# A change to a kernel

A Trainium2 kernel in Tile. Each change is traced through the code before it is run; then its result is given, and at the end why.

## The inputs

From the reference program:

~~~python
kernel_name = 'mk_sandwich_d1_jaxref_r4_2899e7'
_drawn_inputs = setup_inputs
def setup_inputs(seed: int=0):
    np.random.seed(seed)
    _w = jnp.asarray
    def _L0_attn_setup():
        import jax, jax.numpy as jnp
        import numpy as np
        B, S, DIM, HD = (64, 200, 256, 128)
        BASE = 10000.0
        def _rope(t, cos, sin):
            tr = t[..., 0::2]
            ti = t[..., 1::2]
            rr = tr * cos - ti * sin
            ri = tr * sin + ti * cos
            return jnp.stack([rr, ri], axis=-1).reshape(t.shape)
        key = jax.random.key(seed)
        ks = jax.random.split(key, 5)
        x = jax.random.normal(ks[0], (B, S, DIM), jnp.float32)
        si = DIM ** (-0.5)
        so = HD ** (-0.5)
        wq = jax.random.normal(ks[1], (HD, DIM), jnp.float32) * si
        wk = jax.random.normal(ks[2], (HD, DIM), jnp.float32) * si
        wv = jax.random.normal(ks[3], (HD, DIM), jnp.float32) * si
        wo = jax.random.normal(ks[4], (DIM, HD), jnp.float32) * so
        return {'x': x, 'wq': wq, 'wk': wk, 'wv': wv, 'wo': wo}
    _L0_attn_in = _L0_attn_setup()
    def _L0_ffn_setup():
        import jax, jax.numpy as jnp
        import numpy as np
        EPS = 1e-09
        RMS_EPS = 1e-06
        TOP_K = 2
        LOOPS = 2
        def _rmsnorm(x, w):
            var = jnp.mean(x * x, axis=-1, keepdims=True)
            return x * jax.lax.rsqrt(var + RMS_EPS) * w
        def _swiglu(x, w1, w3, w2):
            h = jax.nn.silu(x @ w1) * (x @ w3)
            return h @ w2
        key = jax.random.key(seed)
        ks = jax.random.split(key, 5)
        B, S, D, F, E = (4, 512, 256, 512, 8)
        z = jax.random.normal(ks[0], (B, S, D), dtype=jnp.float32)
        norm_w = jnp.ones((D,), dtype=jnp.float32)
        router_w = jax.random.normal(ks[1], (D, E), dtype=jnp.float32) * 0.02
        w1 = jax.random.normal(ks[2], (E, D, F), dtype=jnp.float32) * 0.02
        w3 = jax.random.normal(ks[3], (E, D, F), dtype=jnp.float32) * 0.02
        w2 = jax.random.normal(ks[4], (E, F, D), dtype=jnp.float32) * 0.02
        return {'z': z, 'norm_w': norm_w, 'router_w': router_w, 'w1': w1, 'w3': w3, 'w2': w2}
    _L0_ffn_in = _L0_ffn_setup()
    _d = {'L0_attn_x': _L0_attn_in['x'], 'L0_attn_wq': _L0_attn_in['wq'], 'L0_attn_wk': _L0_attn_in['wk'], 'L0_attn_wv': _L0_attn_in['wv'], 'L0_attn_wo': _L0_attn_in['wo'], 'L0_ffn_norm_w': _L0_ffn_in['norm_w'], 'L0_ffn_router_w': _L0_ffn_in['router_w'], 'L0_ffn_w1': _L0_ffn_in['w1'], 'L0_ffn_w3': _L0_ffn_in['w3'], 'L0_ffn_w2': _L0_ffn_in['w2']}
    _x0 = _d['L0_attn_x']
    _d['L0_attn_x'] = jax.random.normal(jax.random.fold_in(jax.random.key(seed), 1), (2, 2048, 256), dtype=_x0.dtype)
    del _x0
    return _d
def setup_inputs(seed=0):
    import zlib
    import numpy as np
    out = dict(_drawn_inputs(seed))
    spreads = {'L0_ffn_norm_w': (1.0, 0.6)}
    factors = {'L0_ffn_router_w': 4.253, 'L0_ffn_w1': 3.705, 'L0_ffn_w3': 3.655, 'L0_ffn_w2': 3.656}
    for name, (base, spread) in spreads.items():
        noise = np.random.default_rng([zlib.crc32(name.encode()), seed]).standard_normal(out[name].shape)
        drawn = base * np.exp(spread * noise) if base else spread * noise
        out[name] = jnp.asarray(drawn.astype(out[name].dtype))
    for name, factor in factors.items():
        out[name] = (out[name] * factor).astype(out[name].dtype)
    return out
~~~

## The kernel

This version passes the check below. Lines that stand in the diff are not repeated here, as marked.

~~~python
import math
from contextlib import ExitStack
import concourse.bass as bass
import concourse.tile as tile
from concourse import mybir
from concourse._compat import with_exitstack
from concourse.masks import make_identity
F32 = mybir.dt.float32
I32 = mybir.dt.int32
AF = mybir.ActivationFunctionType
ALU = mybir.AluOpType
AX = mybir.AxisListType
PSUM = bass.MemoryType.PSUM
DRAM = bass.MemoryType.DRAM
P = 128
G = 4
LN_EPS = 1e-5
RMS_EPS = 1e-6
TOPK_EPS = 1e-9
LOOPS = 2
TOP_K = 2
@with_exitstack
def attn_moe_kernel(
    ctx: ExitStack,
    tc: tile.TileContext,
    x: bass.AP,
    wq: bass.AP,
    wk: bass.AP,
    wv: bass.AP,
    wo: bass.AP,
    norm_w: bass.AP,
    router_w: bass.AP,
    w1: bass.AP,
    w3: bass.AP,
    w2: bass.AP,
    cos: bass.AP,
    sin: bass.AP,
    out: bass.AP,
):
    nc = tc.nc
    B, S, D = x.shape
    HD = wq.shape[0]
    E, _, F = w1.shape
    ND = D // P
    NF = F // P
    TB = G * P
    NT = S // P
    NBS = S // TB
    NB = B * NBS
# ... lines 50 to 55 stand in the diff
    left = dict(side="left")
    right = dict(side="right")
    const = ctx.enter_context(tc.tile_pool(name="const", bufs=1, **left))
    wpool = ctx.enter_context(tc.tile_pool(name="experts", bufs=1, **left))
    small = ctx.enter_context(tc.tile_pool(name="small", bufs=4, **left))
    dram = ctx.enter_context(tc.tile_pool(name="scratch", bufs=1, space=DRAM))
    big = ctx.enter_context(tc.tile_pool(name="big", bufs=2, **right))
    x1d = [
# ... lines 64 to 87 stand in the diff
        nc.vector.memset(order[:, e, :], float(E - e))
    ones = const.tile([P, P], F32, name="ones")
    nc.vector.memset(ones, 1.0)
    before = const.tile([P, P], F32, name="before")
    nc.gpsimd.affine_select(
        out=before,
        in_=ones,
        pattern=[[1, P]],
        compare_op=ALU.is_gt,
        fill=0.0,
        base=0,
        channel_multiplier=-1,
    )
# ... lines 101 to 112 stand in the diff
    def rsqrt(dst, src, eps):
        n = dst.shape[1]
# ... lines 115 to 124 stand in the diff
        rsqrt(rstd[:, :n], mv[:, :n, 1], LN_EPS)
        return mv, rstd
    def ln_apply(dst, src, mv, rstd, t):
        nc.vector.tensor_scalar(
            dst, src, mv[:, t, 0:1], rstd[:, t : t + 1], ALU.subtract, ALU.mult
        )
    def load_expert(e):
        a = ND * F
        nc.sync.dma_start(
            out=wall[:, e, :a].rearrange("p (c f) -> p c f", c=ND),
            in_=w1[e].rearrange("(c p) f -> p c f", p=P),
        )
        nc.sync.dma_start(
            out=wall[:, e, a : 2 * a].rearrange("p (c f) -> p c f", c=ND),
            in_=w3[e].rearrange("(c p) f -> p c f", p=P),
        )
        nc.sync.dma_start(
            out=wall[:, e, 2 * a :].rearrange("p (c d) -> p c d", c=NF),
            in_=w2[e].rearrange("(c p) d -> p c d", p=P),
        )
    class Turn:
# ... lines 146 to 168 stand in the diff
                        in1=router[0][:, e, :],
                        op0=ALU.mult,
                        op1=ALU.add,
                        scale=1.0,
# ... lines 173 to 182 stand in the diff
            oh = rpool.tile([P, E, NT], F32, tag=f"{tag}_oh", name=f"{tag}_oh")
            km = rpool.tile([P, 1, NT], F32, tag="km", name="km")
            nc.vector.tensor_reduce(m[:, 0, :], s.rearrange("p e t -> p t e"), AX.X, ALU.max)
            nc.vector.tensor_tensor(oh, s, m.to_broadcast(full), ALU.is_equal)
            nc.vector.tensor_mul(oh, oh, order)
            nc.vector.tensor_reduce(km[:, 0, :], oh.rearrange("p e t -> p t e"), AX.X, ALU.max)
            nc.vector.tensor_tensor(oh, oh, km.to_broadcast(full), ALU.is_equal)
            return m, oh
        def route(self, pool, tag):
            full = [P, E, NT]
            by_t = "p e t -> p t e"
            s = rpool.tile(full, F32, tag="sco", name="sco")
            m = rpool.tile([P, 1, NT], F32, tag="lgm", name="lgm")
            nc.vector.tensor_reduce(m[:, 0, :], self.lg.rearrange(by_t), AX.X, ALU.max)
            nc.vector.tensor_tensor(s, self.lg, m.to_broadcast(full), ALU.subtract)
            nc.scalar.activation(s, s, AF.Exp)
            nc.vector.tensor_reduce(m[:, 0, :], s.rearrange(by_t), AX.X, ALU.add)
            nc.vector.reciprocal(m, m)
            nc.vector.tensor_tensor(s, s, m.to_broadcast(full), ALU.mult)
            m1, oh1 = self.first_of_largest(s, "t1")
            s2 = rpool.tile(full, F32, tag="sco2", name="sco2")
            nc.vector.scalar_tensor_tensor(s2, oh1, -2.0, s, ALU.mult, ALU.add)
            m2, oh2 = self.first_of_largest(s2, "t2")
            den = rpool.tile([P, 1, NT], F32, tag="den", name="den")
# ... lines 207 to 226 stand in the diff
            nc.vector.tensor_tensor(
                posf, cum.rearrange("p e t -> p (e t)"), pc[:, 1, :], ALU.subtract
            )
            first = rpool.tile([P, E], F32, tag="first", name="first")
            num = rpool.tile([P, E, 1], F32, tag="num", name="num")
# ... lines 232 to 244 stand in the diff
            nc.vector.scalar_tensor_tensor(
                off[:, :, 0], off[:, :, 0], float(P), first, ALU.mult, ALU.subtract
            )
            nc.vector.tensor_tensor(pos, pos, off.to_broadcast(full), ALU.add)
            nc.vector.tensor_tensor(posf, posf, pc[:, 0, :], ALU.add)
            self.rows = []
            for k, oh in enumerate((oh1, oh2)):
                nc.vector.tensor_mul(oh, oh, pos)
                pf = rpool.tile([P, NT], F32, tag="pf", name="pf")
                nc.vector.tensor_reduce(pf, oh.rearrange(by_t), AX.X, ALU.add)
# ... lines 255 to 297 stand in the diff
                ln_apply(z[:, t, :], z[:, t, :], mv, rstd, t)
# ... lines 299 to 305 stand in the diff
    with tc.tile_pool(name="proj1", bufs=1, **right) as p1, tc.tile_pool(
        name="proj", bufs=2, **right
# ... lines 308 to 315 stand in the diff
            nc.scalar.dma_start(out=t, in_=w)
            wn.append(t)
        won = p1.tile([P, ND, HD], F32, name="won")
# ... lines 319 to 325 stand in the diff
        cs = p1.tile([P, NT, HD // 2], F32, name="cs")
        sn = p1.tile([P, NT, HD // 2], F32, name="sn")
        nc.scalar.dma_start(out=cs, in_=cos)
        nc.scalar.dma_start(out=sn, in_=sin)
        load_x(1)
        nc.scalar.dma_start(
            out=nw, in_=norm_w.rearrange("(o d) -> o d", o=1).to_broadcast([P, D])
# ... lines 333 to 356 stand in the diff
            hT = pp.tile([P, ND, TB], F32, tag="hT", name="hT")
            for c in range(ND):
                tp = ps_t.tile([P, G, P], F32, tag="tp", name="tp_h")
                for t in range(G):
                    nc.tensor.transpose(tp[:, t, :], h[:, t, c * P : (c + 1) * P], ident)
                nc.scalar.copy(hT[:, c, :].rearrange("p (t s) -> p t s", t=G), tp)
# ... lines 363 to 369 stand in the diff
                        lhsT=hT[:, c, t * P : (t + 1) * P],
                        rhs=wqkvT[:, c, :],
                        start=(c == 0),
                        stop=(c == ND - 1),
                    )
                nc.scalar.copy(vn[b][:, ti, :], pm[:, 2 * HD :])
                tc_ = pp.tile([P, 2, HD // 2, 2], F32, tag="rc", name="rc")
                ts_ = pp.tile([P, 2, HD // 2, 2], F32, tag="rs", name="rs")
                src = pm[:, : 2 * HD].rearrange("p (j f i) -> p j f i", j=2, i=2)
                shape = [P, 2, HD // 2, 2]
                nc.vector.tensor_tensor(
                    tc_, src, cs[:, ti, None, :, None].to_broadcast(shape), ALU.mult
                )
                nc.vector.tensor_tensor(
                    ts_, src, sn[:, ti, None, :, None].to_broadcast(shape), ALU.mult
                )
                dst = qk[:, t].rearrange("p j (f i) -> p j f i", i=2)
                nc.gpsimd.tensor_tensor(
                    dst[:, :, :, 0], tc_[:, :, :, 0], ts_[:, :, :, 1], ALU.subtract
                )
                nc.gpsimd.tensor_tensor(
                    dst[:, :, :, 1], tc_[:, :, :, 1], ts_[:, :, :, 0], ALU.add
                )
            return qk
        def transpose_qk(n, qk):
            b, g = divmod(n, NBS)
            for j in range(2):
                tp = ps_t.tile([P, G, P], F32, tag="tp", name="tp_qk")
                for t in range(G):
                    nc.tensor.transpose(tp[:, t, :], qk[:, t, j, :], ident)
                nc.any.tensor_copy(
                    qkT[b][:, j, g * TB : (g + 1) * TB].rearrange("p (t s) -> p t s", t=G), tp
                )
        waiting = None
        for n in range(NB):
            qk = project(n)
            if waiting is not None:
                transpose_qk(*waiting)
            waiting = (n, qk)
        transpose_qk(*waiting)
        tp = ps_t.tile([P, D], F32, tag="tp", name="tp_rw")
# ... lines 411 to 421 stand in the diff
    def spread_router(pool, tag):
        rwb = p_v.tile([P, E, D], F32, tag="v", name="rwb")
        for e in range(0, E, 2):
            tp = pool.tile([P, 2, D], F32, tag=tag, name="tp_rb")
            for j in range(2):
                pick = ident[:E, e + j : e + j + 1].to_broadcast([E, P])
                nc.tensor.matmul(tp[:, j, :], lhsT=pick, rhs=rwT, start=True, stop=True)
            nc.vector.tensor_copy(rwb[:, e : e + 2, :], tp)
        return rwb
    KC = 512
# ... lines 432 to 438 stand in the diff
        name="att_o", bufs=1, space=PSUM
    ) as ps_o:
        def scores(b, qi):
            m4 = small.tile([P, NKC], F32, tag="m4", name="m4")
            chunks = []
            for c in range(NKC):
                sc = ps_s.tile([P, KC], F32, tag="sc", name="sc")
                nc.tensor.matmul(
                    sc,
                    lhsT=qkT[b][:, 0, qi * P : (qi + 1) * P],
                    rhs=qkT[b][:, 1, c * KC : (c + 1) * KC],
                    start=True,
                    stop=True,
                )
                nc.vector.tensor_reduce(m4[:, c : c + 1], sc, AX.X, ALU.max)
                chunks.append(sc)
            nm = small.tile([P, 1], F32, tag="nm", name="nm")
            nc.vector.tensor_reduce(nm, m4, AX.X, ALU.max)
            nc.vector.tensor_scalar_mul(nm, nm, -SCALE)
            pr = []
            s4 = small.tile([P, NKC], F32, tag="s4", name="s4")
            for c in range(NKC):
                pc = pprob.tile([P, KC], F32, tag="pr", name="pr")
                nc.scalar.activation(
                    pc, chunks[c], AF.Exp, bias=nm, scale=SCALE, accum_out=s4[:, c : c + 1]
                )
                pr.append(pc)
            rs = small.tile([P, 1], F32, tag="rsum", name="rsum", bufs=8)
            nc.vector.tensor_reduce(rs, s4, AX.X, ALU.add)
            nc.vector.reciprocal(rs, rs)
            return pr, rs
        def values(b, prs, po, k0, k1):
            for kk in range(k0, k1, 2):
                tp = ps_t.tile([P, 2, QG, P], F32, tag="tp", name="tp_p")
                for j in range(2):
                    c, k = divmod((kk + j) * P, KC)
                    for i, (pr, _) in enumerate(prs):
# ... lines 476 to 515 stand in the diff
        for i in range(0, len(tiles), QG):
            b, q0 = tiles[i]
            prs, ready = ready, []
            po = ps_o.tile([P, QG * P], F32, tag="po", name="po")
            for j in range(QG):
                if i + QG + j < len(tiles):
                    ready.append(scores(*tiles[i + QG + j]))
                values(b, prs, po, j * NT // QG, (j + 1) * NT // QG)
            attention_out(b, q0, prs, po)
# ... lines 525 to 553 stand in the diff
            for c in range(ND):
# ... lines 555 to 560 stand in the diff
            )
            p1 = ps_h.tile([P, F], F32, tag="p1", name="p1")
            p3 = ps_h.tile([P, F], F32, tag="p3", name="p3")
            for j, ps in enumerate((p1, p3)):
                for c in range(ND):
                    o = j * A + c * F
                    nc.tensor.matmul(
                        ps,
                        lhsT=self.xT[:, c, :],
                        rhs=wall[:, bass.ds(self.e, 1), o : o + F].rearrange("p o f -> p (o f)"),
                        start=(c == 0),
                        stop=(c == ND - 1),
                    )
            a = fp.tile([P, F], F32, tag="a", name="a")
            nc.scalar.activation(a, p1, AF.Silu)
            self.g = fp.tile([P, F], F32, tag="g", name="g")
            nc.vector.tensor_tensor(self.g, a, p3, ALU.mult)
        def turn_hidden(self):
            tp = ps_g.tile([P, NF, P], F32, tag="tg", name="tg")
            for f in range(NF):
                nc.tensor.transpose(tp[:, f, :], self.g[:, f * P : (f + 1) * P], ident)
            self.gT = fp.tile([P, NF, P], F32, tag="gT", name="gT")
            nc.vector.tensor_copy(self.gT, tp)
        def mix(self):
            py = ps_x.tile([P, D], F32, tag="y", name="py")
            for f in range(NF):
                o = 2 * A + f * D
                nc.tensor.matmul(
                    py,
                    lhsT=self.gT[:, f, :],
                    rhs=wall[:, bass.ds(self.e, 1), o : o + D].rearrange("p o d -> p (o d)"),
                    start=(f == 0),
# ... lines 593 to 626 stand in the diff
    jobs[0].turned()
    for m in range(n + 2):
        if m + 3 < n:
            jobs[m + 3].load()
        if m < n:
            jobs[m].hidden()
        if 0 <= m - 1 < n:
            jobs[m - 1].turn_hidden()
        if m + 1 < n:
            jobs[m + 1].turned()
        if m - 2 >= 0:
            jobs[m - 2].mix()
        if m < n:
# ... lines 640 to 646 stand in the diff
        np.arange(0, hd, 2, dtype=np.float32) / np.float32(hd)
    )
    ang = np.zeros((seq, hd // 2), np.float32)
    ang[1:] = np.arange(seq - 1, dtype=np.float32)[:, None] * inv_freq[None, :]
    def by_tile(a):
        return np.ascontiguousarray(a.reshape(seq // P, P, hd // 2).transpose(1, 0, 2))
    return by_tile(np.cos(ang)), by_tile(np.sin(ang))
_INS = [
    "L0_attn_x",
    "L0_attn_wq",
    "L0_attn_wk",
    "L0_attn_wv",
    "L0_attn_wo",
    "L0_ffn_norm_w",
    "L0_ffn_router_w",
    "L0_ffn_w1",
    "L0_ffn_w3",
    "L0_ffn_w2",
]
def kernel(**inputs):
    import numpy as np
    import concourse.bacc as bacc
    from concourse.bass_utils import run_bass_kernel_spmd
    nc = bacc.Bacc("TRN2", target_bir_lowering=False, num_devices=1)
    arrays = {f"in_{name}": np.ascontiguousarray(inputs[name]) for name in _INS}
    _, seq, _ = inputs["L0_attn_x"].shape
    arrays["rope_cos"], arrays["rope_sin"] = _rope_tables(seq, inputs["L0_attn_wq"].shape[0])
    args = [
        nc.dram_tensor(name, a.shape, mybir.dt.from_np(a.dtype), kind="ExternalInput").ap()
        for name, a in arrays.items()
    ]
    args.append(
        nc.dram_tensor("out_0", inputs["L0_attn_x"].shape, F32, kind="ExternalOutput").ap()
    )
    with tile.TileContext(nc) as tc:
        attn_moe_kernel(tc, *args)
    r = run_bass_kernel_spmd(nc, [arrays], core_ids=[0])
    return r.results[0]["out_0"]
~~~

## The check

Each version is built for the chip and then run in the instruction-level simulator with its race detector on. The run must end, and the outputs must be finite and agree with the reference within bounds. A version can fail by a data race, a semaphore race, a deadlock, NaN or inf, wrong values, a read of memory that it has not written, or a refusal by the build. The simulator fills memory that was never written with NaN and refuses most reads of bytes that still belong to an earlier tile. Tile gives a tile its slot at its first write; tiles of one tag take their slots in the order in which the code first writes them, while other ready work may be reordered; a deadlock over slots is found when the kernel is built.

## Change 1, to the kernel above

~~~diff
--- before.py
+++ after.py
@@ -50,6 +50,8 @@
     SCALE = 1.0 / math.sqrt(HD)
     NX = TOP_K * NT + E - 1
     WE = 2 * ND * F + NF * D
+    R = D + E + 4
+    C_W, C_ID = D, D + E
     xb = x.rearrange("b s d -> (b s) d").rearrange("(n t p) d -> n p t d", t=G, p=P)
     x2 = x.rearrange("b s d -> (b s) d").rearrange("(n t p) d -> n p t d", t=2, p=P)
     ob = out.rearrange("b s d -> (b s) d").rearrange("(n t p) d -> n p t d", t=2, p=P)
@@ -64,24 +66,16 @@
         [dram.tile([P, 2, D], F32, name=f"x1d{b}_{i}", tag=f"x1d{b}_{i}") for i in range(NT // 2)]
         for b in range(B)
     ]
-    zd = [
-        [
-            [
-                dram.tile([P, 2, D], F32, name=f"zd{b}_{l}_{i}", tag=f"zd{b}_{l}_{i}")
-                for i in range(NT // 2)
-            ]
-            for l in range(LOOPS)
-        ]
-        for b in range(B)
-    ]
-    xs_d = [dram.tile([NX * P, D], F32, name=f"xs{b}", tag=f"xs{b}") for b in range(B)]
-    ys_d = [
-        [dram.tile([NX * P, D], F32, name=f"ys{b}_{l}", tag=f"ys{b}_{l}") for l in range(LOOPS)]
+    zd = [dram.tile([S + P, D], F32, name=f"zd{b}", tag=f"zd{b}") for b in range(B)]
+    def zrows(b, i):
+        return zd[b][2 * i * P : 2 * (i + 1) * P, :].rearrange("(t p) d -> p t d", p=P)
+    xs_d = [
+        [dram.tile([NX * P, R], F32, name=f"xs{b}_{l}", tag=f"xs{b}_{l}") for l in range(LOOPS)]
         for b in range(B)
     ]
     ident = const.tile([P, P], F32, name="ident")
     make_identity(nc, ident)
-    neg_half = const.tile([P, G], F32, name="neg_half")
+    neg_half = const.tile([P, NT], F32, name="neg_half")
     nc.vector.memset(neg_half, -0.5)
     order = const.tile([P, E, NT], F32, name="order")
     for e in range(E):
@@ -101,12 +95,17 @@
     steps = const.tile([P, E, NT], F32, name="steps")
     for t in range(NT):
         nc.vector.memset(steps[:, :, t], float(t * P))
-    tiles_i = const.tile([P, NX, E - 1], F32, name="tiles_i")
+    tiles_i = const.tile([P, NX, E], F32, name="tiles_i")
     for i in range(NX):
         nc.vector.memset(tiles_i[:, i, :], float(i))
-    one_row = const.tile([P, E * NT], F32, name="one_row")
-    nc.vector.memset(one_row, 1.0)
+    token = const.tile([P, NT, 1], I32, name="token")
+    nc.gpsimd.iota(token[:, :, 0], pattern=[[P, NT]], base=0, channel_multiplier=1)
     nw = const.tile([P, D], F32, name="nw")
+    csum = const.tile([P, E], F32, name="csum")
+    woT = const.tile([P, D + E], F32, name="woT")
+    mvs = [const.tile([P, 3, NT, 2], F32, name=f"mvs{b}") for b in range(B)]
+    rds = [const.tile([P, 3, NT], F32, name=f"rds{b}") for b in range(B)]
+    yw = [const.tile([P, NT, E], F32, name=f"yw{b}") for b in range(B)]
     rwT = const.tile([E, D], F32, name="rwT")
     p_v = ctx.enter_context(tc.tile_pool(name="values", bufs=2, **left))
     wall = wpool.tile([P, E, WE], F32, name="wall")
@@ -115,10 +114,15 @@
         v = small.tile([P, G], F32, tag="rs_v", name="rs_v")
         nc.vector.tensor_scalar_add(v[:, :n], src, eps)
         nc.gpsimd.tensor_tensor(dst, v[:, :n], neg_half[:, :n], ALU.pow)
-    def ln_stats(src, n):
+    def ln_stats(src, n, kept=None):
         st = small.tile([P, G, 6], F32, tag="ln_st", name="ln_st")
-        mv = small.tile([P, G, 2], F32, tag="ln_mv", name="ln_mv")
-        rstd = small.tile([P, G], F32, tag="ln_rstd", name="ln_rstd")
+        if kept is None:
+            mv = small.tile([P, G, 2], F32, tag="ln_mv", name="ln_mv")
+            rstd = small.tile([P, G], F32, tag="ln_rstd", name="ln_rstd")
+        else:
+            b, k, t0 = kept
+            mv = mvs[b][:, k, t0 : t0 + n, :]
+            rstd = rds[b][:, k, t0 : t0 + n]
         for t in range(n):
             nc.vector.bn_stats(st[:, t, :], src[:, t, :])
             nc.vector.bn_aggr(mv[:, t, :], st[:, t, :])
@@ -146,23 +150,71 @@
         def __init__(self, b, loop):
             self.b, self.loop = b, loop
         def start(self):
-            self.zn = big.tile([P, NT, D], F32, tag="big", name="zn")
+            self.zn = big.tile([P, NT, R], F32, tag="big", name="zn")
             self.lg = rpool.tile([P, E, NT], F32, tag="lg", name="lg", bufs=2)
-        def normed(self, z, i):
+            nc.vector.tensor_copy(
+                self.zn[:, :, C_ID:].bitcast(I32), token.to_broadcast([P, NT, R - C_ID])
+            )
+        def load(self, i):
+            z = rpool.tile([P, 2, D], F32, tag="z", name="z", bufs=2)
+            nc.sync.dma_start(out=z, in_=zrows(self.b, i))
+            return z
+        def first_logits(self):
+            full = [P, NT, E]
+            def col(a):
+                return a.rearrange("p (t o) -> p t o", o=1).to_broadcast(full)
+            mx, my, m1 = (mvs[self.b][:, k, :, 0] for k in range(3))
+            rx, ry, r1 = (rds[self.b][:, k, :] for k in range(3))
+            sd = rpool.tile([P, NT], F32, tag="fl_sd", name="fl_sd")
+            sh = rpool.tile([P, NT], F32, tag="fl_sh", name="fl_sh")
+            self.rms = rpool.tile([P, NT], F32, tag="fl_rms", name="fl_rms")
+            acc = rpool.tile(full, F32, tag="cum", name="fl_acc")
+            tmp = rpool.tile(full, F32, tag="pos", name="fl_tmp")
+            ms = rpool.tile([P, NT], F32, tag="fl_ms", name="fl_ms")
+            nc.vector.tensor_mul(ms, mvs[self.b][:, 2, :, 1], r1)
+            nc.vector.tensor_mul(ms, ms, r1)
+            nc.vector.tensor_scalar_add(ms, ms, RMS_EPS)
+            nc.gpsimd.tensor_tensor(self.rms, ms, neg_half, ALU.pow)
+            nc.vector.scalar_tensor_tensor(
+                sd, mvs[self.b][:, 0, :, 1], LN_EPS, rx, ALU.add, ALU.mult
+            )
+            nc.vector.tensor_mul(sh, my, ry)
+            nc.vector.tensor_tensor(sh, mx, sh, ALU.subtract)
+            nc.vector.tensor_tensor(sh, sh, m1, ALU.subtract)
+            nc.vector.tensor_tensor(acc, vn[self.b][:, :, HD:], col(sd), ALU.mult)
+            nc.vector.tensor_tensor(tmp, yw[self.b], col(ry), ALU.mult)
+            nc.vector.tensor_add(acc, acc, tmp)
+            nc.vector.tensor_tensor(
+                tmp, csum.rearrange("p (o e) -> p o e", o=1).to_broadcast(full), col(sh), ALU.mult
+            )
+            nc.vector.tensor_add(acc, acc, tmp)
+            nc.vector.tensor_mul(sd, r1, self.rms)
+            nc.vector.tensor_tensor(self.lg.rearrange("p e t -> p t e"), acc, col(sd), ALU.mult)
+        def first_norm(self, z, i):
+            for t in range(2):
+                nc.vector.scalar_tensor_tensor(
+                    self.zn[:, 2 * i + t, :D],
+                    z[:, t, :],
+                    self.rms[:, 2 * i + t : 2 * i + t + 1],
+                    nw,
+                    ALU.mult,
+                    ALU.mult,
+                )
+        def norm(self, z, i):
             ss = small.tile([P, 2], F32, tag="ss", name="ss")
-            sq = rpool.tile([P, D], F32, tag="sq", name="sq")
+            sq = rpool.tile([P, D], F32, tag="junk", name="sq")
             for t in range(2):
                 nc.scalar.activation(sq, z[:, t, :], AF.Square, accum_out=ss[:, t : t + 1])
             nc.vector.tensor_scalar_mul(ss, ss, 1.0 / D)
             rstd = small.tile([P, 2], F32, tag="rms", name="rms")
             rsqrt(rstd, ss, RMS_EPS)
             for t in range(2):
-                zn = self.zn[:, 2 * i + t, :]
+                zn = self.zn[:, 2 * i + t, :D]
                 nc.vector.scalar_tensor_tensor(
                     zn, z[:, t, :], rstd[:, t : t + 1], nw, ALU.mult, ALU.mult
                 )
                 for e in range(E):
-                    pd = rpool.tile([P, D], F32, tag="pd", name="pd")
+                    pd = rpool.tile([P, D], F32, tag="junk", name="pd")
                     nc.vector.tensor_tensor_reduce(
                         out=pd,
                         in0=zn,
@@ -173,10 +225,6 @@
                         scalar=0.0,
                         accum_out=self.lg[:, e, 2 * i + t : 2 * i + t + 1],
                     )
-        def norm(self, i):
-            z = rpool.tile([P, 2, D], F32, tag="z", name="z", bufs=2)
-            nc.sync.dma_start(out=z, in_=zd[self.b][self.loop][i])
-            self.normed(z, i)
         def first_of_largest(self, s, tag):
             full = [P, E, NT]
             m = rpool.tile([P, 1, NT], F32, tag=f"{tag}_m", name=f"{tag}_m")
@@ -207,20 +255,20 @@
             nc.vector.tensor_add(den, m1, m2)
             nc.vector.tensor_scalar_add(den, den, TOPK_EPS)
             nc.vector.reciprocal(den, den)
-            self.wt = [
-                rpool.tile([P, NT], F32, tag=f"wt{k}", name=f"wt{k}", bufs=2) for k in range(2)
-            ]
-            nc.vector.tensor_mul(self.wt[0], m1[:, 0, :], den[:, 0, :])
-            nc.vector.tensor_mul(self.wt[1], m2[:, 0, :], den[:, 0, :])
             ch = rpool.tile(full, F32, tag="ch", name="ch")
             nc.vector.tensor_add(ch, oh1, oh2)
+            cw = self.zn[:, :, C_W : C_W + E]
+            nc.vector.tensor_tensor(s, s, ch, ALU.mult)
+            nc.vector.tensor_tensor(
+                cw, s.rearrange(by_t), den.rearrange("p o t -> p t o").to_broadcast([P, NT, E]), ALU.mult
+            )
             chf = ch.rearrange("p e t -> p (e t)")
             pc = pool.tile([P, 2, E * NT], F32, tag=tag, name="pc")
             nc.tensor.matmul(pc[:, 0, :], lhsT=before, rhs=chf, start=True, stop=True)
             nc.tensor.matmul(pc[:, 1, :], lhsT=ones, rhs=chf, start=True, stop=True)
             cum = rpool.tile(full, F32, tag="cum", name="cum")
             nc.vector.tensor_tensor_scan(
-                cum.rearrange("p e t -> p (e t)"), one_row, pc[:, 1, :], 0.0, ALU.mult, ALU.add
+                cum.rearrange("p e t -> p (e t)"), ones[:, : E * NT], pc[:, 1, :], 0.0, ALU.mult, ALU.add
             )
             pos = rpool.tile(full, F32, tag="pos", name="pos")
             posf = pos.rearrange("p e t -> p (e t)")
@@ -232,13 +280,13 @@
             nc.vector.memset(first[:, 0:1], 0.0)
             nc.vector.tensor_copy(first[:, 1:], cum[:, : E - 1, NT - 1])
             nc.vector.tensor_tensor(num[:, :, 0], cum[:, :, NT - 1], first, ALU.subtract)
-            more = rpool.tile(full, F32, tag="more", name="more")
+            more = rpool.tile(full, F32, tag="sco2", name="more")
             nc.vector.tensor_tensor(more, num.to_broadcast(full), steps, ALU.is_gt)
             nt = rpool.tile([P, E], F32, tag="nt", name="nt")
             nc.vector.tensor_reduce(nt, more, AX.X, ALU.add)
             end = rpool.tile([P, 1, E], F32, tag="end", name="end")
             nc.vector.tensor_tensor_scan(
-                end[:, 0, :], one_row[:, :E], nt, 0.0, ALU.mult, ALU.add
+                end[:, 0, :], ones[:, :E], nt, 0.0, ALU.mult, ALU.add
             )
             off = rpool.tile([P, E, 1], F32, tag="off", name="off")
             nc.vector.tensor_tensor(off[:, :, 0], end[:, 0, :], nt, ALU.subtract)
@@ -255,43 +303,30 @@
                 pi = rpool.tile([P, NT], I32, tag=f"row{k}", name=f"row{k}", bufs=2)
                 nc.vector.tensor_copy(pi, pf)
                 self.rows.append(pi)
-            past = rpool.tile([P, NX, E - 1], F32, tag="past", name="past")
+            past = rpool.tile([P, NX, E + 1], F32, tag="past", name="past")
+            nc.vector.memset(past[:, :, 0:1], 1.0)
             nc.vector.tensor_tensor(
-                past, tiles_i, end[:, :, : E - 1].to_broadcast([P, NX, E - 1]), ALU.is_ge
-            )
+                past[:, :, 1:], tiles_i, end.to_broadcast([P, NX, E]), ALU.is_ge
+            )
+            self.of = rpool.tile([P, NX, E], F32, tag="of", name="of", bufs=2)
+            nc.vector.tensor_tensor(self.of, past[:, :, :E], past[:, :, 1:], ALU.subtract)
             ef = rpool.tile([P, NX], F32, tag="ef", name="ef")
-            nc.vector.tensor_reduce(ef, past, AX.X, ALU.add)
+            nc.vector.tensor_reduce(ef, past[:, :, 1:E], AX.X, ALU.add)
             self.expert = rpool.tile([P, NX], I32, tag="expert", name="expert", bufs=2)
             nc.vector.tensor_copy(self.expert, ef)
         def scatter(self, t):
+            group = f"rows{self.b}_{self.loop}"
             for k in range(2):
-                nc.gpsimd.indirect_dma_start(
-                    out=xs_d[self.b],
+                i = nc.gpsimd.indirect_dma_start(
+                    out=xs_d[self.b][self.loop],
                     out_offset=bass.IndirectOffsetOnAxis(ap=self.rows[k][:, t : t + 1], axis=0),
                     in_=self.zn[:, t, :],
                     in_offset=None,
                 )
-        def combine(self, i):
-            z = cpool[0].tile([P, 2, D], F32, tag="zc", name="zc", bufs=2)
-            nc.sync.dma_start(out=z, in_=zd[self.b][self.loop][i])
-            for t in range(2):
-                for k in range(2):
-                    y = cpool[0].tile([P, D], F32, tag="yg", name="yg", bufs=4)
-                    nc.gpsimd.indirect_dma_start(
-                        out=y,
-                        out_offset=None,
-                        in_=ys_d[self.b][self.loop],
-                        in_offset=bass.IndirectOffsetOnAxis(
-                            ap=self.rows[k][:, 2 * i + t : 2 * i + t + 1], axis=0
-                        ),
-                    )
-                    zt = z[:, t, :]
-                    nc.vector.scalar_tensor_tensor(
-                        zt, y, self.wt[k][:, 2 * i + t : 2 * i + t + 1], zt, ALU.mult, ALU.add
-                    )
-            return z
+                tc.declare_no_dep(i.ins, group=group, reason="rows of different pairs")
+                tc.add_to_no_dep_group(group, i.ins)
         def store(self, z, i):
-            x1 = cpool[0].tile([P, 2, D], F32, tag="x1", name="x1", bufs=2)
+            x1 = fp.tile([P, 2, D], F32, tag="x1", name="x1", bufs=2)
             nc.sync.dma_start(out=x1, in_=x1d[self.b][i])
             mv, rstd = ln_stats(z, 2)
             for t in range(2):
@@ -299,7 +334,6 @@
             nc.gpsimd.tensor_tensor(z, z, x1, ALU.add)
             nc.sync.dma_start(out=ob[self.b * NT // 2 + i], in_=z)
     router = []
-    cpool = []
     turns = [[Turn(b, loop) for loop in range(LOOPS)] for b in range(B)]
     qkT = []
     vn = []
@@ -308,8 +342,7 @@
     ) as pp, tc.tile_pool(name="proj_t", bufs=3, space=PSUM) as ps_t, tc.tile_pool(
         name="proj_m", bufs=4, space=PSUM
     ) as ps_m:
-        wqkvT = p1.tile([P, ND, 3 * HD], F32, name="wqkvT")
-        woT = const.tile([P, D], F32, name="woT")
+        wqkvT = p1.tile([P, ND, 3 * HD + E], F32, name="wqkvT")
         wn = []
         for i, w in enumerate((wq, wk, wv)):
             t = p1.tile([P, D], F32, tag=f"wn{i}", name=f"wn{i}")
@@ -319,7 +352,7 @@
         nc.scalar.dma_start(out=won, in_=wo.rearrange("(c p) h -> p c h", p=P))
         xs = []
         def load_x(n):
-            t = pp.tile([P, G, D], F32, tag="x", name="x", bufs=3)
+            t = pp.tile([P, G, D], F32, tag="x", name="x", bufs=2)
             nc.sync.dma_start(out=t, in_=xb[n])
             xs.append(t)
         load_x(0)
@@ -333,24 +366,47 @@
         )
         rwn = p1.tile([P, ND, E], F32, name="rwn")
         nc.scalar.dma_start(out=rwn, in_=router_w.rearrange("(c p) e -> p c e", p=P))
+        nwc = p1.tile([P, ND, 1], F32, name="nwc")
+        with nc.allow_non_contiguous_dma("norm_w by partitions"):
+            nc.scalar.dma_start(out=nwc, in_=norm_w.rearrange("(c p o) -> p c o", p=P, o=1))
         for c in range(ND):
             tp = ps_t.tile([P, 3, P], F32, tag="tp", name="tp_w")
             for i in range(3):
                 nc.tensor.transpose(tp[:, i, :], wn[i][:, c * P : (c + 1) * P], ident)
-            nc.vector.tensor_copy(wqkvT[:, c, :].rearrange("p (i h) -> p i h", i=3), tp)
+            nc.vector.tensor_copy(wqkvT[:, c, : 3 * HD].rearrange("p (i h) -> p i h", i=3), tp)
+            nc.vector.tensor_scalar_mul(wqkvT[:, c, 3 * HD :], rwn[:, c, :], nwc[:, c, :])
         tp = ps_t.tile([P, ND, P], F32, tag="tp", name="tp_wo")
         for c in range(ND):
             nc.tensor.transpose(tp[:, c, :], won[:, c, :], ident)
-        nc.vector.tensor_copy(woT.rearrange("p (c d) -> p c d", c=ND), tp)
+        nc.vector.tensor_copy(woT[:, :D].rearrange("p (c d) -> p c d", c=ND), tp)
+        tp = ps_t.tile([P, 2, E], F32, tag="tp", name="tp_wr")
+        for c in range(ND):
+            nc.tensor.matmul(
+                tp[:, 0, :],
+                lhsT=won[:, c, :],
+                rhs=wqkvT[:, c, 3 * HD :],
+                start=(c == 0),
+                stop=(c == ND - 1),
+            )
+        for c in range(ND):
+            nc.tensor.matmul(
+                tp[:, 1, :],
+                lhsT=ones,
+                rhs=wqkvT[:, c, 3 * HD :],
+                start=(c == 0),
+                stop=(c == ND - 1),
+            )
+        nc.vector.tensor_copy(woT[:, D:], tp[:, 0, :])
+        nc.vector.tensor_copy(csum, tp[:, 1, :])
         def project(n):
             b, g = divmod(n, NBS)
             if g == 0:
                 qkT.append(big.tile([P, 2, S], F32, tag="big", name="qkT"))
-                vn.append(p_v.tile([P, NT, HD], F32, tag="v", name="v"))
+                vn.append(p_v.tile([P, NT, HD + E], F32, tag="v", name="v"))
             if n + 2 < NB:
                 load_x(n + 2)
             xt = xs[n]
-            mv, rstd = ln_stats(xt, G)
+            mv, rstd = ln_stats(xt, G, (b, 0, g * G))
             h = pp.tile([P, G, D], F32, tag="h", name="h", bufs=1)
             for t in range(G):
                 ln_apply(h[:, t, :], xt[:, t, :], mv, rstd, t)
@@ -363,7 +419,7 @@
             qk = pp.tile([P, G, 2, HD], F32, tag="qk", name="qk")
             for t in range(G):
                 ti = g * G + t
-                pm = ps_m.tile([P, 3 * HD], F32, tag="pm", name="pm")
+                pm = ps_m.tile([P, 3 * HD + E], F32, tag="pm", name="pm")
                 for c in range(ND):
                     nc.tensor.matmul(
                         pm,
@@ -411,11 +467,18 @@
         for c in range(ND):
             nc.tensor.transpose(tp[:E, c * P : (c + 1) * P], rwn[:, c, :], ident)
         nc.vector.tensor_copy(rwT, tp[:E, :])
-        zero = pp.tile([P, D], F32, tag="zero", name="zero", bufs=1)
+        zero = p1.tile([P, 1, R], F32, name="zero")
         nc.vector.memset(zero, 0.0)
+        nc.gpsimd.iota(
+            zero[:, :, C_ID].bitcast(I32), pattern=[[0, 1]], base=S, channel_multiplier=1
+        )
         for b in range(B):
-            for i in range(NX):
-                nc.sync.dma_start(out=xs_d[b][i * P : (i + 1) * P, :], in_=zero)
+            nc.sync.dma_start(out=zd[b][S:, :], in_=zero[:, 0, :D])
+            for l in range(LOOPS):
+                nc.sync.dma_start(
+                    out=xs_d[b][l].rearrange("(i p) r -> p i r", p=P),
+                    in_=zero.to_broadcast([P, NX, R]),
+                )
         for e in range(E):
             load_expert(e)
     rpool = ctx.enter_context(tc.tile_pool(name="route", bufs=1, **left))
@@ -432,7 +495,7 @@
     NKC = S // KC
     QG = 2
     with tc.tile_pool(name="prob", bufs=2 * QG * NKC - 4, **right) as pprob, tc.tile_pool(
-        name="probT", bufs=4, **right
+        name="probT", bufs=3, **right
     ) as ppt, tc.tile_pool(name="att", bufs=1, **right) as pa, tc.tile_pool(
         name="att_s", bufs=NKC, space=PSUM
     ) as ps_s, tc.tile_pool(name="att_t", bufs=2, space=PSUM) as ps_t, tc.tile_pool(
@@ -476,40 +539,42 @@
                         nc.tensor.transpose(tp[:, j, i, :], pr[c][:, k : k + P], ident)
                 pt = ppt.tile([P, 2, QG * P], F32, tag="pt", name="pt")
                 src = tp.rearrange("p j i s -> p j (i s)")
-                if kk % 4 == 2:
+                if kk % 8 == 6:
                     nc.scalar.copy(pt, src)
                 else:
                     nc.vector.tensor_copy(pt, src)
                 for j in range(2):
                     nc.tensor.matmul(
                         po,
-                        lhsT=vn[b][:, kk + j, :],
+                        lhsT=vn[b][:, kk + j, :HD],
                         rhs=pt[:, j, :],
                         start=(kk + j == 0),
                         stop=(kk + j == NT - 1),
                     )
         def attention_out(b, q0, prs, po):
             i2 = q0 // QG
-            xr = pa.tile([P, QG, D], F32, tag="xr", name="xr", bufs=2)
+            xr = pa.tile([P, QG, D], F32, tag="xr", name="xr")
             nc.sync.dma_start(out=xr, in_=x2[b * NT // 2 + i2])
             oT = pa.tile([P, QG * P], F32, tag="oT", name="oT")
             nc.scalar.copy(oT, po)
-            py = ps_o.tile([P, QG, D], F32, tag="py", name="py")
-            y = pa.tile([P, QG, D], F32, tag="y", name="y", bufs=2)
+            y = pa.tile([P, QG, D + E], F32, tag="y", name="y")
             for i, (_, rs) in enumerate(prs):
+                py = ps_o.tile([P, D + E], F32, tag="py" if i == 0 else "po", name="py")
                 nc.tensor.matmul(
-                    py[:, i, :], lhsT=oT[:, i * P : (i + 1) * P], rhs=woT, start=True, stop=True
-                )
-                nc.vector.tensor_scalar_mul(y[:, i, :], py[:, i, :], rs)
-            mv, rstd = ln_stats(y, QG)
+                    py, lhsT=oT[:, i * P : (i + 1) * P], rhs=woT, start=True, stop=True
+                )
+                nc.vector.tensor_scalar_mul(y[:, i, :], py, rs)
+            nc.vector.tensor_copy(yw[b][:, q0 : q0 + QG, :], y[:, :, D:])
+            y = y[:, :, :D]
+            mv, rstd = ln_stats(y, QG, (b, 1, q0))
             for i in range(QG):
                 ln_apply(y[:, i, :], y[:, i, :], mv, rstd, i)
             nc.gpsimd.tensor_tensor(xr, xr, y, ALU.add)
             nc.sync.dma_start(out=x1d[b][i2], in_=xr)
-            mv, rstd = ln_stats(xr, QG)
+            mv, rstd = ln_stats(xr, QG, (b, 2, q0))
             for i in range(QG):
                 ln_apply(y[:, i, :], xr[:, i, :], mv, rstd, i)
-            nc.sync.dma_start(out=zd[b][0][i2], in_=y)
+            nc.sync.dma_start(out=zrows(b, i2), in_=y)
         tiles = [(b, q) for b in range(B) for q in range(NT)]
         ready = [scores(*tiles[i]) for i in range(QG)]
         first = turns[0][0]
@@ -525,29 +590,27 @@
             if b == 1:
                 g = q0 // QG
                 if g == 0:
-                    router.append(spread_router(ps_o, "py"))
                     first.start()
+                    first.first_logits()
+                    first.route(ps_o, "py")
                 if g < 4:
-                    first.norm(2 * g)
-                    first.norm(2 * g + 1)
-                elif g == 4:
-                    first.route(ps_o, "py")
-                if g >= 5:
-                    for t in range(6 * (g - 5), min(NT, 6 * (g - 4))):
+                    for j in (2 * g, 2 * g + 1):
+                        first.first_norm(first.load(j), j)
+                    for t in range(4 * g, 4 * g + 4):
                         first.scatter(t)
     fp = ctx.enter_context(tc.tile_pool(name="ffn", bufs=2, **right))
     ps_h = ctx.enter_context(tc.tile_pool(name="ffn_h", bufs=2, space=PSUM))
     ps_g = ctx.enter_context(tc.tile_pool(name="ffn_g", bufs=2, space=PSUM))
     ps_x = ctx.enter_context(tc.tile_pool(name="ffn_x", bufs=1, space=PSUM))
     A = ND * F
-    cpool.append(fp)
     class Job:
         def __init__(self, turn, i):
             self.turn, self.i = turn, i
         def load(self):
-            self.x = fp.tile([P, D], F32, tag="xt", name="xt", bufs=4)
+            self.x = fp.tile([P, R], F32, tag="xt", name="xt", bufs=6)
             nc.sync.dma_start(
-                out=self.x, in_=xs_d[self.turn.b][self.i * P : (self.i + 1) * P, :]
+                out=self.x,
+                in_=xs_d[self.turn.b][self.turn.loop][self.i * P : (self.i + 1) * P, :],
             )
         def turned(self):
             tp = ps_x.tile([P, ND, P], F32, tag="tx", name="tx")
@@ -555,6 +618,18 @@
                 nc.tensor.transpose(tp[:, c, :], self.x[:, c * P : (c + 1) * P], ident)
             self.xT = fp.tile([P, ND, P], F32, tag="xT", name="xT")
             nc.scalar.copy(self.xT, tp)
+            self.w = small.tile([P, 1], F32, tag="w", name="w", bufs=6)
+            pick = small.tile([P, E], F32, tag="pick", name="pick")
+            nc.vector.tensor_tensor_reduce(
+                out=pick,
+                in0=self.x[:, C_W : C_W + E],
+                in1=self.turn.of[:, self.i, :],
+                op0=ALU.mult,
+                op1=ALU.add,
+                scale=1.0,
+                scalar=0.0,
+                accum_out=self.w,
+            )
         def hidden(self):
             self.e = nc.tensor.value_load(
                 self.turn.expert[0:1, self.i : self.i + 1], min_val=0, max_val=E - 1
@@ -593,34 +668,50 @@
                     stop=(f == NF - 1),
                 )
             y = fp.tile([P, D], F32, tag="y", name="y", bufs=3)
-            nc.scalar.copy(y, py)
-            nc.sync.dma_start(
-                out=ys_d[self.turn.b][self.turn.loop][self.i * P : (self.i + 1) * P, :], in_=y
+            nc.scalar.mul(y, py, self.w)
+            nc.gpsimd.indirect_dma_start(
+                out=zd[self.turn.b],
+                out_offset=bass.IndirectOffsetOnAxis(
+                    ap=self.x[:, C_ID : C_ID + 1].bitcast(I32), axis=0
+                ),
+                in_=y,
+                in_offset=None,
+                compute_op=ALU.add,
             )
     seq = [turns[b][loop] for loop in range(LOOPS) for b in range(B)]
     jobs = [Job(turn, i) for turn in seq for i in range(NX)]
     def prepare(k, i):
         nxt = seq[k + 1] if k + 1 < len(seq) else None
         last = seq[k - 1] if k > 0 else None
-        if nxt is not None and i == 2:
-            nxt.start()
-        if i >= 3 and (i - 3) % 2 == 0 and (i - 3) // 2 < NT // 2:
-            j = (i - 3) // 2
-            if last is None:
-                nxt.norm(j)
-            else:
-                z = last.combine(j)
-                if last.loop == LOOPS - 1:
-                    last.store(z, j)
+        if i == 0 and k == 0:
+            router.append(spread_router(ps_x, "tx"))
+        if i == 2:
+            if nxt is not None:
+                nxt.start()
+            if k == 0:
+                nxt.first_logits()
+                nxt.route(ps_x, "tx")
+        j = i - 6
+        if 0 <= j <= NT // 2:
+            src = nxt if nxt is not None else last
+            if j > 0:
+                if k == 0:
+                    nxt.first_norm(held[0], j - 1)
+                    nxt.scatter(2 * j - 2)
+                    nxt.scatter(2 * j - 1)
+                elif nxt is not None:
+                    nxt.norm(held[0], j - 1)
                 else:
-                    nc.sync.dma_start(out=zd[last.b][last.loop + 1][j], in_=z)
-                    nxt.normed(z, j)
-        if nxt is not None:
-            if i == 20:
+                    last.store(held[0], j - 1)
+            if j < NT // 2:
+                held[:] = [src.load(j)]
+        if 0 < k < len(seq) - 1:
+            if i == 17:
                 nxt.route(ps_x, "tx")
-            if 22 <= i < 22 + NT // 2:
-                nxt.scatter(2 * (i - 22))
-                nxt.scatter(2 * (i - 22) + 1)
+            if 19 <= i < 19 + NT // 2:
+                nxt.scatter(2 * (i - 19))
+                nxt.scatter(2 * (i - 19) + 1)
+    held = []
     n = len(jobs)
     for m in range(3):
         jobs[m].load()
@@ -640,7 +731,7 @@
             prepare(*divmod(m, NX))
     last = seq[-1]
     for j in range(NT // 2):
-        last.store(last.combine(j), j)
+        last.store(last.load(j), j)
 def _rope_tables(seq, hd):
     import numpy as np
     inv_freq = np.float32(1.0) / np.float32(10000.0) ** (
~~~

### Trace

1. Hunks in order.
- Constants: `R = D + E + 4` = 268, `C_W` = 256, `C_ID` = 264. `zd` becomes one `[S + P, D]` tile per batch, `xs_d` one `[NX*P, R]` tile per batch and loop, and `ys_d` goes.
- Const pool: `neg_half` and `tiles_i` widen; `token`, `csum`, `mvs`, `rds`, `yw` are new; `woT` moves and widens; `one_row` becomes `ones`.
- `ln_stats` may keep its results in `mvs`/`rds`.
- `Turn`: `zn` has 268 columns; `load`, `first_logits` and `first_norm` are new; weights go into `zn`; `of` is new; scatters are in a no-dependency group; `combine` goes.
- Projection: E extra columns; `x` bufs 3 to 2; `zero` carries ids.
- Attention: `probT`, `xr` and `y` shrink; `py` uses tags "py" and "po"; the first route moves to g = 0.
- Jobs: `xt` bufs 6, `self.w`, accumulating scatter into `zd`; `prepare` is rescheduled.

2. SBUF during attention, bytes per partition, small tiles rounded to 32. `wall` 98304; `big` 2×17152 = 34304; `values` 2×8704 = 17408; const 9248; `small` 1984; `route` 15168; attention 24576 + 6144 + (2048+1024+2112) = 35904. Sum 212320, against about 208 KiB.
Differences from the passing version: big +1536, values +1024, const +1952, small +320, route +1248, attention −6080. Net 0, so the total that already fitted is kept.
Projection: 161248 at the left plus `big`, with about 49376 for `p1` and `pp`, is 210624; it fits. The FFN pool is about 28 KB, below attention's 35904.

3. PSUM. `pm` is 392×4 = 1568 B, one bank. `py` is 264×4 = 1056 B, one bank. Attention holds 4 + 2 + 2 banks. FFN holds 4 + 2 + 2; `rwb`'s `[P, 2, D]` in tag "tx" is exactly 2048 B.
Does `py` in tag "po" block? `nc.scalar.copy(oT, po)` is the last read of `po` and precedes the matmul; no cycle.
`tp_wr` holds two groups in one bank. The Trainium skill's PSUM page says a second `first_mm` breaks a group still open; here the c loop of column 0 ends before column 1 starts, and only bits are cleared, so the data stays.

4. `x` with bufs 2. In `project(0)`, `load_x(2)` stands before the reads of `xs[0]`. Does it deadlock? x2's DMA needs x0's slot; x0's readers are `ln_stats` and `ln_apply`, which need only x0's DMA, already issued. They do not wait on x2 and may run ahead. No cycle.

5. `xt` with bufs 6. At trip m, `load` takes m+3, while job m−2 is still needed by `mix` through `self.x[:, C_ID...]`. Live tiles are m−2 to m+3: six. `w` is made in `turned` (m+1) and read in `mix` (m−2): four live, six slots. At m = 0 only jobs 0 to 3 live; at the end nothing new is loaded.

6. `big` and `values`. `first.start()` takes `qkT[0]`'s slot at b = 1, g = 0, when every batch 0 score is traced. Turn 1's `zn` takes a slot left by turn 0's `zn` or by `qkT[1]`, and turn 2's takes the other; turn 0's scatters and the scores that read `qkT[1]` are traced before both. `rwb` takes `vn[0]`'s slot at k = 0, i = 0: its readers (`values` and the first `first_logits`) came before. `vn[1]` remains for turn 1's `first_logits` at i = 2. `router[0]` is first used at k = 1. All close.

7. `first_logits`. With C = nw·router_w, `vn[..., HD:]` is LN(x)@C and `yw` is y@C, where y is scaled by `rs` together with its extra columns. x@C = (h@C)(var+eps)·rx + mx·csum; `sd` is exactly (var + LN_EPS)·rx. `sh` = mx − my·ry − m1. The sum is (x1 − m1)@C, times r1·rms. `rms` uses var(x1)·r1² as mean z², since z has zero mean. Algebra agrees.
Who writes the operands? `mvs[b]` k = 0 in `project`, 1 and 2 in `attention_out`, covering t0 = 0, 4, 8, 12 and q0 = 0 to 14; `csum` and `woT[:, D:]` in projection. At b = 1, g = 0 batch 0 is complete. Rounding differs at the 1e-6 level; a flip of a near tie is possible but unlikely.
`acc` and `tmp` borrow tags "cum" and "pos"; both are finished before `route` writes those tags. `more` borrows "sco2" after `first_of_largest(s2)`, its last reader.

8. Weights and expert choice. `s*ch/den` gives both chosen weights. `of[e] = past[e] - past[e+1]` is 1 exactly where end[e−1] ≤ i < end[e]; column 0 is memset to 1. For i ≥ end[7] all are 0, so w = 0. `ef` sums columns 1 to 7 as before. `ones[:, : E * NT]` is 128 wide, matching.

9. Ids. `token[p,t]` = p + 128t, and `zrows` row = 2i·128 + 128t + p: same index. Copying ints through VectorE is exact below 2^24. Padding rows carry S + p = 2048 to 2175, inside `[S + P, D]`.
The Trainium skill's DMA page demands unique indices within one accumulating DMA. A tile holds one expert's rows, so a token appears once; a padding row at partition p has its own S + p, since the fill uses "(i p) r -> p i r". Unique.
Padding x is zero, so it adds 0 to rows S and above, which were filled from `zero[:, 0, :D]`. All 268 columns of `zn` are written: D by the norm, E by `cw`, 4 by `start`. Nothing unwritten is read.
Accumulation issued from GpSimd is what that page requires.

10. Order on `zd`. The DMA page warns that accumulates beside other accesses of the same bytes lose additions unless waited for. The DRAM tile `zd[b]` is tracked, and these DMAs are in no group, so they are ordered.
By trips: turn 0's last `mix` is at k = 1, i = 1; turn 2's loads of `zd[0]` start at i = 6. Turn 1's last is at k = 2, i = 1; `zd[1]` is loaded from k = 2, i = 6. The loads at k = 3 for `store` follow turn 2. The final loop follows every mix.

11. `prepare`. j runs 0 to 8 at i = 6 to 14; each trip uses `held[0]` from j−1, then loads j; j = 8 only consumes. Two "z" slots suffice. Routing at 17 and scatters at 19 to 26 precede the next turn's first load at i = 36. At k = 0, `route` at i = 2 precedes the scatters at 7 to 14. During attention, g = 0 to 3 norms tiles 4g to 4g+3 and scatters the same ones.

12. Scatter group: `declare_no_dep` followed by `add_to_no_dep_group`. Do unordered writes meet? Each (token, k) pair has its own `pos`, so rows are disjoint, and `xs_d` is now per loop, so no old reader exists. The zero fill and `Job.load` are outside the group and should keep their edges to each member. The builder's treatment of the group is not printed; this is the main uncertainty.

13. Operands. `nc.scalar.mul(y, py, self.w)` uses a `[P, 1]` scale; the ScalarE page allows a per-partition scale pointer. GpSimd ops touch SBUF only (`ms`, `neg_half`). `nwc` is a `[P, 1]` scalar.

14. Forecast: no certain fault was met. The riskiest new access is the accumulating scatter into `zd`, closed by the unique ids from `base=S, channel_multiplier=1` and by tracked ordering on one tile. The grouped scatters leave a small chance of a race. A pass is expected.

Verdict before the run: it passes the check (chance of passing: 77 in 100).

### Result

The version passed the check.

## Why change 1 passed

A near version read memory that it had not written, or went out of bounds:

~~~text
RuntimeError: Attempt to read data for sbuf tensor zn_2515 (id: 446) accessed memory that's potentially conflicting with
  - qkT_241 (line 402, id: 36)
~~~

From that version to this one:

~~~diff
--- before.py
+++ after.py
@@ -99,6 +99,6 @@
     for i in range(NX):
         nc.vector.memset(tiles_i[:, i, :], float(i))
-    token = const.tile([P, NT], I32, name="token")
-    nc.gpsimd.iota(token, pattern=[[P, NT]], base=0, channel_multiplier=1)
+    token = const.tile([P, NT, 1], I32, name="token")
+    nc.gpsimd.iota(token[:, :, 0], pattern=[[P, NT]], base=0, channel_multiplier=1)
     nw = const.tile([P, D], F32, name="nw")
     csum = const.tile([P, E], F32, name="csum")
@@ -153,5 +153,7 @@
             self.zn = big.tile([P, NT, R], F32, tag="big", name="zn")
             self.lg = rpool.tile([P, E, NT], F32, tag="lg", name="lg", bufs=2)
-            nc.vector.tensor_copy(self.zn[:, :, C_ID].bitcast(I32), token)
+            nc.vector.tensor_copy(
+                self.zn[:, :, C_ID:].bitcast(I32), token.to_broadcast([P, NT, R - C_ID])
+            )
         def load(self, i):
             z = rpool.tile([P, 2, D], F32, tag="z", name="z", bufs=2)
~~~

The riskiest place is `zn`. It lives in tag "big", which has two slots, both first used by `qkT`, and `scatter` sends whole rows: `in_=self.zn[:, t, :]`, all R = 256 + 8 + 4 = 268 columns. The simulator's rule, stated in the check, refuses most reads of bytes that still belong to an earlier tile. So every column needs a writer under `zn`.

The norm writes `:D` (256 columns), `cw` writes `C_W : C_W + E` (8), and `start` writes `self.zn[:, :, C_ID:]` from `token.to_broadcast([P, NT, R - C_ID])` (4). That makes 268.

The near version wrote only `self.zn[:, :, C_ID]`. Columns 265 to 267 of rows t = 0 to 14 still held `qkT` bytes; those of t = 15 lie past the end of `qkT` and had no writer. The message names `zn_2515` as read and `qkT_241` as the conflict; the reader is likely the row scatter, the only printed access that covers those columns. The `[P, NT, 1]` shape of `token` serves the broadcast.

The printed `Job` code takes no value from those three columns: it uses columns below D, the weights, and `C_ID : C_ID + 1`. On a chip the near version would likely only have carried stale padding; not run.

The trace in hindsight. Step 9 decided it: "All 268 columns of `zn` are written: D by the norm, E by `cw`, 4 by `start`" is the count the near version fails. Step 14 ranked the accumulating scatter into `zd` as riskier, though the near run broke on the `zn` row.

One false step: step 4's "which need only x0's DMA". `rsqrt` inside `ln_stats` also reads `neg_half`, written by an earlier memset; the no-cycle finding stands. The byte sums of step 2 recount to 212320 and a net change of 0.

Step 12 rested on unprinted builder behaviour for the no-dependency group, and step 7's rounding size was a guess. The pass shows only that neither failed this check; it does not measure the rounding.

To carry over. When a row is widened with padding columns and moved whole by a DMA, count the columns written under the new tile's name against the columns the DMA reads, padding included, above all where the tile reuses another tile's slot.
